# First full version of the Perceiver layer kernel: cross-attention, decayed linear attention and top-2 expert mix on hand-placed semaphores

A Trainium2 kernel in raw Bass, reviewed for correctness before it was run.

## The reference

~~~python
import numpy as np
import jax
import jax.numpy as jnp
def _softmax(x, axis=-1):
    return jax.nn.softmax(x, axis=axis)
def _gelu(x):
    return jax.nn.gelu(x, approximate=True)
def _silu(x):
    return jax.nn.silu(x)
def _sigmoid(x):
    return jax.nn.sigmoid(x)
def _layernorm(x, axis=-1, eps=1e-05):
    m = jnp.mean(x, axis=axis, keepdims=True)
    v = jnp.var(x, axis=axis, keepdims=True)
    return (x - m) / jnp.sqrt(v + eps)
def _scatter_add(tgt, idx, src, axis=0):
    return tgt.at[idx].add(src)
def _segment_sum(src, seg, n):
    return jax.ops.segment_sum(src, seg, n)
kernel_name = 'mk_perceiver_d1_seqx_r8_818b73'
def setup_inputs(seed: int=0):
    np.random.seed(seed)
    _w = jnp.asarray
    def _rec_inputs():
        import jax
        import jax.numpy as jnp
        _rk = jax.random.key(seed)
        x = -1.394e-06 + 0.9999 * jax.random.normal(jax.random.fold_in(_rk, 1), (4, 128, 128), jnp.float32)
        _lenS = 128 - jax.random.randint(jax.random.fold_in(_rk, 7), (4,), 0, max(1, 128 // 4) + 1, jnp.int32)
        _lenS2 = 2048 - jax.random.randint(jax.random.fold_in(_rk, 8), (4,), 0, max(1, 2048 // 4) + 1, jnp.int32)
        _ctx_1024P = jax.random.normal(jax.random.fold_in(_rk, 11), (4, 16, 128), jnp.float32)
        _ctx_1024c = jax.random.dirichlet(jax.random.fold_in(_rk, 511), 0.3 * jnp.ones((16,), jnp.float32), (4, 2048))
        _ctx_1024t = jnp.einsum('bsk,bkd->bsd', _ctx_1024c, _ctx_1024P)
        _ctx_1024t = _ctx_1024t * jax.lax.rsqrt(jnp.mean(jnp.square(_ctx_1024t)) + 1e-12) * 0.953939
        ctx_1024 = -0.000392918 + 0.999932 * (_ctx_1024t + 0.3 * jax.random.normal(jax.random.fold_in(_rk, 611), (4, 2048, 128), jnp.float32))
        _validS = jnp.arange(128)[None, :] < _lenS[:, None]
        _validS2 = jnp.arange(2048)[None, :] < _lenS2[:, None]
        _causal = jnp.tril(jnp.ones((128, 128), dtype=bool))
        mask_BxS2_bk0 = jnp.logical_not(jnp.broadcast_to(_validS2[:, :], (4, 2048)))
        return (x, ctx_1024, mask_BxS2_bk0)
    x, ctx_1024, mask_BxS2_bk0 = _rec_inputs()
    def _L0_xattn_setup():
        import jax, jax.numpy as jnp
        import numpy as np
        DIM = 128
        DIM_LATENT = 128
        DIM_HEAD = 64
        INNER = max(DIM, DIM_LATENT)
        HEADS = INNER // DIM_HEAD
        SCALE = DIM_HEAD ** (-0.5)
        LN_EPS = 1e-05
        RMS_EPS = 1e-08
        def layernorm(x, g, b):
            mu = jnp.mean(x, axis=-1, keepdims=True)
            var = jnp.mean(jnp.square(x - mu), axis=-1, keepdims=True)
            return (x - mu) * jax.lax.rsqrt(var + LN_EPS) * g + b
        def rmsnorm(x, gamma):
            n = jnp.linalg.norm(x, axis=-1, keepdims=True) * x.shape[-1] ** (-0.5)
            return x / jnp.maximum(n, RMS_EPS) * gamma
        key = jax.random.key(seed)
        ks = jax.random.split(key, 8)
        b, n, nl = (8, 256, 64)
        x = jax.random.normal(ks[0], (b, n, DIM), dtype=jnp.float32)
        latents = jax.random.normal(ks[1], (b, nl, DIM_LATENT), dtype=jnp.float32)
        mask = jax.random.randint(ks[2], (b, n), 0, 2).astype(bool)
        init = lambda k, shape, fan_in: jax.random.normal(k, shape, jnp.float32) * fan_in ** (-0.5)
        return {'x': x, 'latents': latents, 'mask': mask, 'ln_x_g': jnp.ones((DIM,), jnp.float32), 'ln_x_b': jnp.zeros((DIM,), jnp.float32), 'ln_l_g': jnp.ones((DIM_LATENT,), jnp.float32), 'ln_l_b': jnp.zeros((DIM_LATENT,), jnp.float32), 'q_gamma': jnp.ones((DIM_HEAD,), jnp.float32), 'k_gamma': jnp.ones((DIM_HEAD,), jnp.float32), 'W_q': init(ks[3], (DIM_LATENT, INNER), DIM_LATENT), 'W_kv': init(ks[4], (DIM, 2 * INNER), DIM), 'W_out': init(ks[5], (INNER, DIM_LATENT), INNER), 'b_out': jnp.zeros((DIM_LATENT,), jnp.float32)}
    _L0_xattn_all = _L0_xattn_setup()
    _L0_xattn_in = {k: v for k, v in _L0_xattn_all.items() if k in ('ln_x_g', 'ln_x_b', 'ln_l_g', 'ln_l_b', 'q_gamma', 'k_gamma', 'W_q', 'W_kv', 'W_out', 'b_out')}
    del _L0_xattn_all
    def _L0_attn_setup():
        import jax, jax.numpy as jnp
        import numpy as np
        DECAY = 0.99
        LR = 0.01
        def _reference_tuple_inner(x, Wk, bk, Wv, bv, Wq, bq, Wo, bo):
            B, S, D = x.shape
            M = Wk.shape[0]
            k = jnp.einsum('bsd,md->bsm', x, Wk) + bk
            v = jnp.einsum('bsd,md->bsm', x, Wv) + bv
            q = jnp.einsum('bsd,md->bsm', x, Wq) + bq
            def step(state, kvq):
                k_t, v_t, q_t = kvq
                out_t = jnp.einsum('bij,bj->bi', state, q_t)
                state = DECAY * state + LR * jnp.einsum('bi,bj->bij', v_t, k_t)
                return (state, out_t)
            state0 = jnp.zeros((B, M, M), x.dtype)
            xs = (jnp.swapaxes(k, 0, 1), jnp.swapaxes(v, 0, 1), jnp.swapaxes(q, 0, 1))
            state, outs = jax.lax.scan(step, state0, xs)
            outs = jnp.swapaxes(outs, 0, 1)
            y = jnp.einsum('bsm,dm->bsd', outs, Wo) + bo
            return (y, state)
        key = jax.random.key(seed)
        ks = jax.random.split(key, 6)
        B, S, D, M = (4, 512, 128, 128)
        sD = 1.0 / np.sqrt(D)
        sM = 1.0 / np.sqrt(M)
        return {'x': jax.random.normal(ks[0], (B, S, D), dtype=jnp.float32), 'Wk': jax.random.uniform(ks[1], (M, D), jnp.float32, -sD, sD), 'bk': jnp.zeros((M,), jnp.float32), 'Wv': jax.random.uniform(ks[2], (M, D), jnp.float32, -sD, sD), 'bv': jnp.zeros((M,), jnp.float32), 'Wq': jax.random.uniform(ks[3], (M, D), jnp.float32, -sD, sD), 'bq': jnp.zeros((M,), jnp.float32), 'Wo': jax.random.uniform(ks[4], (D, M), jnp.float32, -sM, sM), 'bo': jnp.zeros((D,), jnp.float32)}
    _L0_attn_all = _L0_attn_setup()
    _L0_attn_in = {k: v for k, v in _L0_attn_all.items() if k in ('Wk', 'bk', 'Wv', 'bv', 'Wq', 'bq', 'Wo', 'bo')}
    del _L0_attn_all
    def _L0_ffn_setup():
        import jax, jax.numpy as jnp
        import numpy as np
        D_MODEL = 128
        N_EXPERTS = 8
        TOP_K = 2
        B, S = (4, 256)
        key = jax.random.key(seed)
        k_x, k_g, k_w = jax.random.split(key, 3)
        x = jax.random.normal(k_x, (B, S, D_MODEL), dtype=jnp.float32)
        gate_w = jax.random.normal(k_g, (N_EXPERTS, D_MODEL), dtype=jnp.float32) * (1.0 / np.sqrt(D_MODEL))
        bound = float(np.sqrt(6.0 / (D_MODEL + D_MODEL)))
        weight = jax.random.uniform(k_w, (N_EXPERTS, D_MODEL, D_MODEL), dtype=jnp.float32, minval=-bound, maxval=bound)
        return {'x': x, 'gate_w': gate_w, 'weight': weight}
    _L0_ffn_all = _L0_ffn_setup()
    _L0_ffn_in = {k: v for k, v in _L0_ffn_all.items() if k in ('gate_w', 'weight')}
    del _L0_ffn_all
    return {'x': x, 'ctx_1024': ctx_1024, 'mask_BxS2_bk0': mask_BxS2_bk0, 'L0_xattn_ln_x_g': _L0_xattn_in['ln_x_g'], 'L0_xattn_ln_x_b': _L0_xattn_in['ln_x_b'], 'L0_xattn_ln_l_g': _L0_xattn_in['ln_l_g'], 'L0_xattn_ln_l_b': _L0_xattn_in['ln_l_b'], 'L0_xattn_q_gamma': _L0_xattn_in['q_gamma'], 'L0_xattn_k_gamma': _L0_xattn_in['k_gamma'], 'L0_xattn_W_q': _L0_xattn_in['W_q'], 'L0_xattn_W_kv': _L0_xattn_in['W_kv'], 'L0_xattn_W_out': _L0_xattn_in['W_out'], 'L0_xattn_b_out': _L0_xattn_in['b_out'], 'L0_attn_Wk': _L0_attn_in['Wk'], 'L0_attn_bk': _L0_attn_in['bk'], 'L0_attn_Wv': _L0_attn_in['Wv'], 'L0_attn_bv': _L0_attn_in['bv'], 'L0_attn_Wq': _L0_attn_in['Wq'], 'L0_attn_bq': _L0_attn_in['bq'], 'L0_attn_Wo': _L0_attn_in['Wo'], 'L0_attn_bo': _L0_attn_in['bo'], 'L0_ffn_gate_w': _L0_ffn_in['gate_w'], 'L0_ffn_weight': _L0_ffn_in['weight']}
def reference(x, ctx_1024, mask_BxS2_bk0, L0_xattn_ln_x_g, L0_xattn_ln_x_b, L0_xattn_ln_l_g, L0_xattn_ln_l_b, L0_xattn_q_gamma, L0_xattn_k_gamma, L0_xattn_W_q, L0_xattn_W_kv, L0_xattn_W_out, L0_xattn_b_out, L0_attn_Wk, L0_attn_bk, L0_attn_Wv, L0_attn_bv, L0_attn_Wq, L0_attn_bq, L0_attn_Wo, L0_attn_bo, L0_ffn_gate_w, L0_ffn_weight):
    import jax
    import jax.numpy as jnp
    def _L0_xattn_ref(x, latents, mask, ln_x_g, ln_x_b, ln_l_g, ln_l_b, q_gamma, k_gamma, W_q, W_kv, W_out, b_out):
        import jax, jax.numpy as jnp
        import numpy as np
        DIM = 128
        DIM_LATENT = 128
        DIM_HEAD = 64
        INNER = max(DIM, DIM_LATENT)
        HEADS = INNER // DIM_HEAD
        SCALE = DIM_HEAD ** (-0.5)
        LN_EPS = 1e-05
        RMS_EPS = 1e-08
        def layernorm(x, g, b):
            mu = jnp.mean(x, axis=-1, keepdims=True)
            var = jnp.mean(jnp.square(x - mu), axis=-1, keepdims=True)
            return (x - mu) * jax.lax.rsqrt(var + LN_EPS) * g + b
        def rmsnorm(x, gamma):
            n = jnp.linalg.norm(x, axis=-1, keepdims=True) * x.shape[-1] ** (-0.5)
            return x / jnp.maximum(n, RMS_EPS) * gamma
        b, n, _ = x.shape
        nl = latents.shape[1]
        xn = layernorm(x, ln_x_g, ln_x_b)
        ln = layernorm(latents, ln_l_g, ln_l_b)
        q = ln @ W_q
        kv = jnp.concatenate([xn @ W_kv, ln @ W_kv], axis=1)
        k, v = (kv[..., :INNER], kv[..., INNER:])
        to_heads = lambda t: t.reshape(t.shape[0], t.shape[1], HEADS, DIM_HEAD).transpose(0, 2, 1, 3)
        q, k, v = (to_heads(q), to_heads(k), to_heads(v))
        qn = rmsnorm(q, q_gamma) * SCALE
        kn = rmsnorm(k, k_gamma)
        sim = jnp.einsum('bhid,bhjd->bhij', qn, kn)
        full_mask = jnp.pad(mask, ((0, 0), (0, nl)), constant_values=True)
        neg = -jnp.finfo(sim.dtype).max
        sim = jnp.where(full_mask[:, None, None, :], sim, neg)
        attn = jax.nn.softmax(sim.astype(jnp.float32), axis=-1).astype(sim.dtype)
        out = jnp.einsum('bhij,bhjd->bhid', attn, v)
        out = out.transpose(0, 2, 1, 3).reshape(b, nl, INNER)
        return out @ W_out + b_out
    def _L0_attn_ref(x, Wk, bk, Wv, bv, Wq, bq, Wo, bo):
        import jax, jax.numpy as jnp
        import numpy as np
        DECAY = 0.99
        LR = 0.01
        def _reference_tuple_inner(x, Wk, bk, Wv, bv, Wq, bq, Wo, bo):
            B, S, D = x.shape
            M = Wk.shape[0]
            k = jnp.einsum('bsd,md->bsm', x, Wk) + bk
            v = jnp.einsum('bsd,md->bsm', x, Wv) + bv
            q = jnp.einsum('bsd,md->bsm', x, Wq) + bq
            def step(state, kvq):
                k_t, v_t, q_t = kvq
                out_t = jnp.einsum('bij,bj->bi', state, q_t)
                state = DECAY * state + LR * jnp.einsum('bi,bj->bij', v_t, k_t)
                return (state, out_t)
            state0 = jnp.zeros((B, M, M), x.dtype)
            xs = (jnp.swapaxes(k, 0, 1), jnp.swapaxes(v, 0, 1), jnp.swapaxes(q, 0, 1))
            state, outs = jax.lax.scan(step, state0, xs)
            outs = jnp.swapaxes(outs, 0, 1)
            y = jnp.einsum('bsm,dm->bsd', outs, Wo) + bo
            return (y, state)
        return _reference_tuple_inner(x, Wk, bk, Wv, bv, Wq, bq, Wo, bo)[0]
    def _L0_ffn_ref(x, gate_w, weight):
        import jax, jax.numpy as jnp
        import numpy as np
        D_MODEL = 128
        N_EXPERTS = 8
        TOP_K = 2
        B, S = (4, 256)
        logits = jnp.einsum('bsd,ed->bse', x, gate_w)
        topk_vals, topk_idx = jax.lax.top_k(logits, TOP_K)
        topk_weights = jax.nn.softmax(topk_vals, axis=-1)
        one_hot = jax.nn.one_hot(topk_idx, N_EXPERTS, dtype=x.dtype)
        weights_full = jnp.einsum('bsk,bske->bse', topk_weights, one_hot)
        expert_out = jnp.einsum('bsd,edh->bseh', x, weight)
        out = jnp.einsum('bse,bseh->bsh', weights_full, expert_out)
        return out
    x = x + _L0_xattn_ref(ctx_1024, _layernorm(x, axis=-1), mask_BxS2_bk0, L0_xattn_ln_x_g, L0_xattn_ln_x_b, L0_xattn_ln_l_g, L0_xattn_ln_l_b, L0_xattn_q_gamma, L0_xattn_k_gamma, L0_xattn_W_q, L0_xattn_W_kv, L0_xattn_W_out, L0_xattn_b_out)
    x = x + _L0_attn_ref(_layernorm(x, axis=-1), L0_attn_Wk, L0_attn_bk, L0_attn_Wv, L0_attn_bv, L0_attn_Wq, L0_attn_bq, L0_attn_Wo, L0_attn_bo)
    x = x + _L0_ffn_ref(_layernorm(x, axis=-1), L0_ffn_gate_w, L0_ffn_weight)
    return x
_drawn_inputs = setup_inputs
def setup_inputs(seed=0):
    import zlib
    import numpy as np
    out = dict(_drawn_inputs(seed))
    spreads = {'L0_xattn_ln_x_g': (1.0, 0.2),
     'L0_xattn_ln_x_b': (0.0, 0.1),
     'L0_xattn_ln_l_g': (1.0, 0.2),
     'L0_xattn_ln_l_b': (0.0, 0.1),
     'L0_xattn_q_gamma': (1.0, 0.2),
     'L0_xattn_k_gamma': (1.0, 0.2),
     'L0_xattn_b_out': (0.0, 0.1),
     'L0_attn_bk': (0.0, 0.1),
     'L0_attn_bv': (0.0, 0.1),
     'L0_attn_bq': (0.0, 0.1),
     'L0_attn_bo': (0.0, 0.1)}
    factors = {}
    for name, (base, spread) in spreads.items():
        noise = np.random.default_rng([zlib.crc32(name.encode()), seed]).standard_normal(out[name].shape)
        drawn = base * np.exp(spread * noise) if base else spread * noise
        out[name] = jnp.asarray(drawn.astype(out[name].dtype))
    for name, factor in factors.items():
        out[name] = (out[name] * factor).astype(out[name].dtype)
    return out
~~~

## The kernel

A first version; none has passed the check yet.

The kernel computes the whole layer in one launch, with one instruction stream per engine and explicit semaphores. Layer norms are folded into the projections through a centring matrix and an indicator column. The context is streamed in 16 groups through a software pipeline built on `run_steps`. Weight products such as `wproj`, `wT`, `vo`, `w2t` and `g2` are formed once on TensorE and copied out by ScalarE. The recurrent attention becomes a masked decay matrix, and the experts are mixed by top-2 weights at the end.

~~~python
from contextlib import ExitStack
import concourse.bass as bass
import numpy as np
from concourse import mybir
ALU = mybir.AluOpType
ACT = mybir.ActivationFunctionType
F32 = mybir.dt.float32
U8 = mybir.dt.uint8
U32 = mybir.dt.uint32
AX = mybir.AxisListType
P = 128
B = 4
S2 = 2048
H = 2
DH = P // H
E = 8
TG = 4
TPB = S2 // P
GPB = TPB // TG
NG = B * GPB
LN_EPS = 1e-5
SSQ_MIN = DH * 1e-16
DECAY, LR = 0.99, 0.01
FIRST = dict(g_l=(0, 1), b_l=(1, 2), g_x=(2, 3), b_x=(3, 4), ident=(4, 132), cent=(132, 260), wq=(260, 388),
             wk=(388, 516), wv=(516, 644), wout=(644, 772))
LATER = dict(decay=(0, 128), wkT=(128, 256), wvT=(256, 384), wqT=(384, 512), woT=(512, 640), gate=(640, 648))
ROWS = dict(bk=(0, 128), bv=(128, 256), bq=(256, 384), e_last=(384, 512))
BCAST = dict(b_out=(0, 128), b_o=(128, 256), q_gamma=(256, 320), k_gamma=(320, 384), iota=(384, 392))
def build(nc, x, ctx_x, mask, first, later, rows, bcast, experts, out):
    ctx = ExitStack()
    with ctx:
        def sb(name, shape, dt=F32):
            return ctx.enter_context(nc.sbuf_tensor(name, shape, dt))
        def ps(name, shape):
            return ctx.enter_context(nc.psum_tensor(name, shape, F32))
        def sem(name):
            return ctx.enter_context(nc.semaphore(name))
        w1 = sb("w1", [P, 772])
        w2 = sb("w2", [P, 648])
        w1_ = {k: w1[:, a:z] for k, (a, z) in FIRST.items()}
        w2_ = {k: w2[:, a:z] for k, (a, z) in LATER.items()}
        row = sb("row", [1, 512])
        row_ = {k: row[:, a:z] for k, (a, z) in ROWS.items()}
        bc = sb("bc", [P, 392])
        bc_ = {k: bc[:, a:z] for k, (a, z) in BCAST.items()}
        ident = w1_["ident"]
        wexp = sb("wexp", [P, E, P])
        mask8 = sb("mask8", [P, B, TPB], U8)
        maskf = sb("maskf", [P, B, TPB])
        xin = sb("xin", [P, B, P])
        xres = sb("xres", [P, B, P])
        xmid = sb("xmid", [P, B, P])
        xctx = sb("xctx", [P, GPB, TG, P])
        zt = sb("zt", [P, GPB, TG, P])
        zT = sb("zT", [P, 2, TG, P])
        ksq = sb("ksq", [P, TG * P])
        sims = sb("sims", [P, 2, TG * H, P])
        prob = sb("prob", [P, GPB, TG, H * P])
        amat = sb("amat", [P, 2, P])
        wproj = sb("wproj", [P, 3, P])
        wT = sb("wT", [P, 2, 2, P])
        vo = sb("vo", [P, 2, H, P + 1])
        gam = sb("gam", [P, H, DH])
        zl = sb("zl", [P, B, P])
        zlT = sb("zlT", [P, B, P])
        qksq = sb("qksq", [P, 2, B * P])
        qn = sb("qn", [P, B * H, DH])
        qg = sb("qg", [P, B, P])
        qT = sb("qT", [P, B, P])
        qw = sb("qw", [P, 2, B, H, P])
        siml = sb("siml", [P, B * H, P])
        probl = sb("probl", [P, B, H * P])
        y = sb("y", [P, 2, B, H, P])
        bst = sb("bst", [P, TG, 6])
        stt = sb("stt", [P, 6, TG])
        nb = sb("nb", [P, 12])
        nl = sb("nl", [P, 12])
        ny = sb("ny", [P, 12])
        nt = sb("nt", [P, 2, 12])
        nr = sb("nr", [P, 2, 12])
        rs = sb("rs", [P, 2, TG])
        nm = sb("nm", [P, 2, TG])
        mk = sb("mk", [P, 2, TG])
        qnb = sb("qnb", [P, 16])
        qnl = sb("qnl", [P, 16])
        qny = sb("qny", [P, 16])
        qnt = sb("qnt", [P, 2, 16])
        qnr = sb("qnr", [P, 16])
        w2t = sb("w2t", [P, 3, P])
        g2 = sb("g2", [P, 2, P])
        zT2 = sb("zT2", [P, B, P])
        uT = sb("uT", [P, B, P])
        att = sb("att", [P, B, P])
        v2 = sb("v2", [P, B, P])
        den = sb("den", [P, B, H])
        xl3 = sb("xl3", [P, B, P])
        zT3 = sb("zT3", [P, B, P])
        logit = sb("logit", [P, B, E])
        top = sb("top", [P, B, 8])
        topi = sb("topi", [P, B, 8], U32)
        topf = sb("topf", [P, B, 2])
        dif = sb("dif", [P, B])
        ex = sb("ex", [P, B])
        wt2 = sb("wt2", [P, B, 2])
        ex1 = sb("ex1", [P, B])
        we0 = sb("we0", [P, B, E])
        we = sb("we", [P, B, E])
        acc = sb("acc", [P, B, 2, P])
        pT = ps("pT", [P, TG, P])
        pK = [ps(f"pK{i}", [P, TG * P]) for i in range(2)]
        pS = [ps(f"pS{i}", [P, TG * H, P]) for i in range(2)]
        pY = ps("pY", [P, 512])
        SA, SB_ = pS[0][:, 0:4, :], pS[0][:, 4:8, :]
        SC, SD = pS[1][:, 0:4, :], pS[1][:, 4:8, :]
        s_x = sem("s_x_loaded")
        s_w1 = sem("s_first_weights_loaded")
        s_bc = sem("s_vectors_loaded")
        s_w2 = sem("s_later_weights_loaded")
        s_mask = sem("s_mask_loaded")
        s_exp_w = sem("s_expert_weights_loaded")
        s_ctx = [sem(f"s_context_loaded{i}") for i in range(GPB)]
        s_out = sem("s_out_stored")
        dv = sem("s_vector_step")
        s_maskf = sem("s_mask_float")
        s_amat = sem("s_a_ready")
        s_lnin = sem("s_latent_variance")
        s_lnout = sem("s_latent_rsqrt")
        s_zl = sem("s_latents_normalised")
        s_pe0 = sem("s_weight_products")
        s_wcopy = sem("s_weight_products_copied")
        s_lT = sem("s_latents_transposed")
        s_lTc = sem("s_latents_transposed_copied")
        s_qk = sem("s_q_and_k_of_latents")
        s_qksq = sem("s_q_and_k_squared")
        s_qnb = sem("s_q_and_k_sums")
        s_qny = sem("s_q_and_k_rsqrt")
        s_qg = sem("s_q_scaled")
        s_qT = sem("s_q_transposed")
        s_qTc = sem("s_q_transposed_copied")
        s_qw = sem("s_qw_product")
        s_qwc = sem("s_qw_copied")
        s_siml = sem("s_latent_scores")
        s_simlc = sem("s_latent_scores_scaled")
        s_probl = sem("s_latent_probs")
        s_yl = sem("s_latent_sums")
        s_ylc = sem("s_latent_sums_copied")
        s_lns = sem("s_group_scale_ready")
        s_z = sem("s_group_normalised")
        s_T = sem("s_group_transposed")
        s_Tc = sem("s_group_transposed_copied")
        s_K = sem("s_group_keys")
        s_Ksq = sem("s_group_keys_squared")
        s_nb = sem("s_group_sums_ready")
        s_ny = sem("s_group_rsqrt")
        s_S = sem("s_group_scores")
        s_Sc = sem("s_group_scores_scaled")
        s_P = sem("s_group_probs")
        s_PV = sem("s_group_summed")
        s_Y = sem("s_batch_sums_copied")
        s_t = {n: sem("s_tail_" + n) for n in
               ("o", "var1", "rsq1", "z2", "T2", "T2c", "u", "uc", "sv", "att", "v2", "y2", "var2", "rsq2",
                "z3", "T3", "T3c", "logit", "dif", "exp", "e", "acc")}
        block = ctx.enter_context(nc.Block())
        def has(b, i, k):
            return not isinstance(b, int) or 0 <= GPB * b + i + k < NG
        def run_steps(eng, step):
            for i in range(GPB):
                step(-1, i)
            with eng.Fori(0, B - 1) as b:
                for i in range(GPB):
                    step(b, i)
            for i in range(GPB):
                step(B - 1, i)
        @block.sync
        def _(sp):
            sp.dma_start(xin[:], x.rearrange("b s d -> s b d")).then_inc(s_x, 16)
            sp.dma_start(w1[:], first).then_inc(s_w1, 16)
            src = ctx_x.rearrange("b (p j t) d -> j p b (t d)", p=P, j=GPB)
            def load(b, i):
                if isinstance(b, int) and b < 0:
                    pass
                else:
                    sp.wait_ge(s_z, (TG + 1) * (GPB * b + i + 1))
                sp.dma_start(xctx[:, i, :, :].rearrange("p t d -> p (t d)"),
                             src[i, :, bass.ds(b + 1, 1), :].rearrange("p b n -> p (b n)")).then_inc(s_ctx[i], 16)
            for i in range(GPB):
                load(-1, i)
            sp.dma_start(w2[:], later).then_inc(s_w2, 16)
            with sp.Fori(0, B - 1) as b:
                for i in range(GPB):
                    load(b, i)
            sp.dma_start(wexp[:], experts.rearrange("e d h -> d e h")).then_inc(s_exp_w, 16)
            sp.wait_ge(s_t["acc"], B)
            sp.dma_start(out.rearrange("b s d -> s b d"), xmid[:]).then_inc(s_out, 16)
            sp.wait_ge(s_out, 16)
        @block.gpsimd
        def _(pool):
            pool.dma_start(mask8[:], mask.rearrange("b (p t) -> p b t", p=P)).then_inc(s_mask, 16)
            def step(b, i):
                if has(b, i, 4):
                    g4 = GPB * b + i + 4
                    pool.wait_ge(s_lns, g4 + 1)
                    if not (isinstance(b, int) and b < 0):
                        pool.wait_ge(s_PV, g4 + 1)
                    pool.wait_ge(s_mask, 16)
                    for t in range(TG):
                        nc.gpsimd.tensor_scalar(zt[:, i, t, 0:P - 1], xctx[:, i, t, 0:P - 1], rs[:, i % 2, t:t + 1],
                                                nm[:, i % 2, t:t + 1], ALU.mult, ALU.add).then_inc(s_z, 1)
                    nc.gpsimd.tensor_copy(zt[:, i, :, P - 1], mk[:, i % 2, :]).then_inc(s_z, 1)
            run_steps(pool, step)
        @block.scalar
        def _(act):
            act.dma_start(bc[:], bcast.partition_broadcast(P)).then_inc(s_bc, 16)
            act.dma_start(row[:], rows).then_inc(s_bc, 16)
            def rsqrt_guess(src, mid, dst, ready, done, n):
                act.wait_ge(ready, n)
                nc.scalar.activation(mid, src, ACT.Ln).then_inc(done, 1)
                act.wait_ge(done, 2 * n - 1)
                nc.scalar.activation(dst, mid, ACT.Exp, scale=-0.5).then_inc(done, 1)
            def copy(dst, src, ready, n, done):
                act.wait_ge(ready, n)
                nc.scalar.copy(dst, src).then_inc(done, 1)
            rsqrt_guess(qnb[:, 0:B], qnl[:, 0:B], qny[:, 0:B], s_lnin, s_lnout, 1)
            rsqrt_guess(qnb[:, 4:4 + B], qnl[:, 4:4 + B], qny[:, 4:4 + B], s_lnin, s_lnout, 2)
            copy(wproj[:], SA[:, 0:3, :], s_pe0, 1, s_wcopy)
            copy(wT[:].rearrange("p a b d -> p (a b) d"), SB_, s_pe0, 2, s_wcopy)
            copy(zlT[:], pT[:], s_lT, 1, s_lTc)
            for n in range(2):
                act.wait_ge(s_qk, n + 1)
                nc.scalar.activation(qksq[:, n, :], pK[n][:], ACT.Square).then_inc(s_qksq, 1)
            copy(vo[:].rearrange("p a h d -> p (a h) d")[:, :, 0:P], SC, s_pe0, 3, s_wcopy)
            rsqrt_guess(qnb[:], qnl[:], qny[:], s_qnb, s_qny, 1)
            copy(qT[:], pT[:], s_qT, 1, s_qTc)
            for n in range(2 * H):
                copy(qw[:, n // H, :, n % H, :], [SA, SB_, SC, SD][n], s_qw, n + 1, s_qwc)
            copy(w2t[:], pK[0][:, 0:3 * P].rearrange("p (a d) -> p a d", a=3), s_pe0, 4, s_wcopy)
            copy(g2[:], pK[1][:, 0:2 * P].rearrange("p (a d) -> p a d", a=2), s_pe0, 5, s_wcopy)
            act.wait_ge(s_simlc, 1)
            nc.scalar.activation(probl[:].rearrange("p b n -> p (b n)"), siml[:].rearrange("p a n -> p (a n)"),
                                 ACT.Exp).then_inc(s_probl, 1)
            copy(y[:, 0].rearrange("p b h n -> p (b h) n"), pS[1][:], s_yl, 1, s_ylc)
            def step(b, i):
                g = GPB * b + i
                if has(b, i, 2):
                    act.wait_ge(s_K, g + 3)
                    if not (isinstance(b, int) and g + 2 < 1):
                        act.wait_ge(s_nb, g + 4)
                    nc.scalar.activation(ksq[:], pK[i % 2][:], ACT.Square).then_inc(s_Ksq, 1)
                if has(b, i, 1):
                    k = (i + 1) % GPB
                    act.wait_ge(s_Sc, g + 2)
                    act.wait_ge(s_PV, g + 2)
                    nc.scalar.activation(prob[:, k].rearrange("p t n -> p (t n)"),
                                         sims[:, k % 2].rearrange("p a n -> p (a n)"), ACT.Exp).then_inc(s_P, 1)
                if has(b, i, 2) or has(b, i, 4):
                    lo, hi = (0 if has(b, i, 2) else 8), (12 if has(b, i, 4) else 8)
                    n = g + 5
                    act.wait_ge(s_nb, n)
                    nc.scalar.activation(nl[:, lo:hi], nb[:, lo:hi], ACT.Ln).then_inc(s_ny, 1)
                    act.wait_ge(s_ny, 2 * n - 1)
                    nc.scalar.activation(ny[:, lo:hi], nl[:, lo:hi], ACT.Exp, scale=-0.5).then_inc(s_ny, 1)
                if has(b, i, 0) and i == GPB - 1:
                    act.wait_ge(s_PV, GPB + g + 1)
                    nc.scalar.copy(y[:, 1].rearrange("p b h n -> p b (h n)")[:, bass.ds(b, 1), :]
                                   .rearrange("p o n -> p (o n)"), pY[:, 0:H * P]).then_inc(s_Y, 1)
                if has(b, i, 3):
                    act.wait_ge(s_T, g + 4)
                    nc.scalar.copy(zT[:, (i + 1) % 2], pT[:]).then_inc(s_Tc, 1)
            run_steps(act, step)
            rsqrt_guess(qnb[:, 0:B], qnl[:, 0:B], qny[:, 0:B], s_t["var1"], s_t["rsq1"], 1)
            copy(zT2[:], pT[:], s_t["T2"], 1, s_t["T2c"])
            copy(uT[:].rearrange("p b s -> p (b s)"), pK[0][:], s_t["u"], 1, s_t["uc"])
            copy(v2[:].rearrange("p b s -> p (b s)"), pK[1][:], s_t["sv"], 2, s_t["v2"])
            rsqrt_guess(qnb[:, 0:B], qnl[:, 0:B], qny[:, 0:B], s_t["var2"], s_t["rsq2"], 1)
            copy(zT3[:], pT[:], s_t["T3"], 1, s_t["T3c"])
            act.wait_ge(s_t["dif"], 1)
            nc.scalar.activation(ex[:], dif[:], ACT.Exp).then_inc(s_t["exp"], 1)
        @block.tensor
        def _(pe):
            mm = nc.tensor.matmul
            pe.sem_inc(s_PV, GPB)
            pe.wait_ge(s_amat, 2)
            pe.wait_ge(s_w1, 16)
            mm(SA[:, 0, :], amat[:, 0, :], w1_["wq"])
            mm(SA[:, 1, :], amat[:, 0, :], w1_["wk"])
            mm(SA[:, 2, :], amat[:, 1, :], w1_["wk"]).then_inc(s_pe0, 1)
            am = amat[:].rearrange("p a d -> p (a d)")
            mm(SB_[:, 0:2, :].rearrange("p a d -> p (a d)"), w1_["wk"], am)
            mm(SB_[:, 2:4, :].rearrange("p a d -> p (a d)"), w1_["wv"], am).then_inc(s_pe0, 1)
            pe.wait_ge(s_zl, 2)
            for b in range(B):
                last = nc.tensor.transpose(pT[:, b, :], zl[:, b, :], ident)
            last.then_inc(s_lT, 1)
            pe.wait_ge(s_wcopy, 1)
            pe.wait_ge(s_lTc, 1)
            for n in range(2):
                for b in range(B):
                    last = mm(pK[n][:, b * P:(b + 1) * P], zlT[:, b, :], wproj[:, n, :])
                last.then_inc(s_qk, 1)
            pe.wait_ge(s_wcopy, 2)
            for a in range(2):
                for h in range(H):
                    r = slice(h * DH, (h + 1) * DH)
                    last = mm([SC, SD][h][:, a, :], wT[r, 1, a, :], w1_["wout"][r, :])
            last.then_inc(s_pe0, 1)
            pe.wait_ge(s_qg, 1)
            for b in range(B):
                last = nc.tensor.transpose(pT[:, b, :], qg[:, b, :], ident)
            last.then_inc(s_qT, 1)
            pe.wait_ge(s_qTc, 1)
            pe.wait_ge(s_wcopy, 4)
            for n in range(2 * H):
                a, h = n // H, n % H
                r = slice(h * DH, (h + 1) * DH)
                mm([SA, SB_, SC, SD][n].rearrange("p b d -> p (b d)"), wT[r, 0, a, :],
                   qT[r, :, :].rearrange("p b d -> p (b d)")).then_inc(s_qw, 1)
            pe.wait_ge(s_w2, 16)
            pe.wait_ge(s_bc, 32)
            pe.wait_ge(s_qg, 1)
            pe.wait_ge(s_qksq, 2)
            for n, (w, o) in enumerate((("wkT", "bk"), ("wvT", "bv"), ("wqT", "bq"))):
                mm(pK[0][:, n * P:(n + 1) * P], w2_[w], w1_["cent"], start=True, stop=False)
                last = mm(pK[0][:, n * P:(n + 1) * P], row_[o], row_["e_last"], start=False, stop=True)
            last.then_inc(s_pe0, 1)
            pe.wait_ge(s_wcopy, 5)
            mm(pK[1][:, 0:P], w2t[:, 2, :], w2t[:, 0, :])
            mm(pK[1][:, P:2 * P], w2t[:, 1, :], w2_["woT"]).then_inc(s_pe0, 1)
            pe.wait_ge(s_qwc, 4)
            for b in range(B):
                last = mm(pS[0][:, 2 * b:2 * b + 2, :].rearrange("p h n -> p (h n)"), zlT[:, b, :],
                          qw[:, 0, b].rearrange("p h n -> p (h n)"))
            last.then_inc(s_siml, 1)
            pe.wait_ge(s_probl, 1)
            for b in range(B):
                last = mm(pS[1][:, 2 * b:2 * b + 2, :].rearrange("p h n -> p (h n)"), zl[:, b, :], probl[:, b, :])
            last.then_inc(s_yl, 1)
            pe.wait_ge(s_ylc, 1)
            pe.wait_ge(s_wcopy, 6)
            def step(b, i):
                g = GPB * b + i
                if has(b, i, 0):
                    pe.wait_ge(s_P, g + 1)
                    if i == 0 and not (isinstance(b, int) and b == 0):
                        pe.wait_ge(s_Y, b)
                    for t in range(TG):
                        last = mm(pY[:, 0:H * P], zt[:, i, t, :], prob[:, i, t, :],
                                  start=(i == 0 and t == 0), stop=(i == GPB - 1 and t == TG - 1))
                    last.then_inc(s_PV, 1)
                if has(b, i, 2):
                    k = i % 2
                    pe.wait_ge(s_Tc, g + 3)
                    if not (isinstance(b, int) and g + 2 < 2):
                        pe.wait_ge(s_Ksq, g + 1)
                    for t in range(TG):
                        last = mm(pK[k][:, t * P:(t + 1) * P], zT[:, k, t, :], wproj[:, 2, :])
                    last.then_inc(s_K, 1)
                    if not (isinstance(b, int) and g + 2 < 2):
                        pe.wait_ge(s_Sc, g + 1)
                    q = qw[:, 1].rearrange("p b h n -> p b (h n)")[:, bass.ds(b + (i + 2) // GPB, 1), :]\
                        .rearrange("p o n -> p (o n)")
                    for t in range(TG):
                        last = mm(pS[k][:, 2 * t:2 * t + 2, :].rearrange("p h n -> p (h n)"), zT[:, k, t, :], q)
                    last.then_inc(s_S, 1)
                if has(b, i, 3):
                    pe.wait_ge(s_z, (TG + 1) * (g + 4))
                    if not (isinstance(b, int) and g + 3 < 1):
                        pe.wait_ge(s_Tc, g + 3)
                    for t in range(TG):
                        last = nc.tensor.transpose(pT[:, t, :], zt[:, (i + 3) % GPB, t, :], ident)
                    last.then_inc(s_T, 1)
            run_steps(pe, step)
            bank = [pK[0][:, :], pK[1][:, :], SA.rearrange("p a n -> p (a n)"), SB_.rearrange("p a n -> p (a n)")]
            pe.wait_ge(s_Y, B)
            pe.wait_ge(s_Ksq, NG)
            pe.wait_ge(s_Sc, NG)
            for b in range(B):
                for h in range(H):
                    o = bank[b][:, h * (P + 1):(h + 1) * (P + 1)]
                    mm(o, y[:, 0, b, h, :], vo[:, 0, h, :], start=True, stop=False)
                    last = mm(o, y[:, 1, b, h, :], vo[:, 1, h, :], start=False, stop=True)
                last.then_inc(s_t["o"], 1)
            pe.wait_ge(s_t["z2"], 2)
            for b in range(B):
                last = nc.tensor.transpose(pT[:, b, :], zl[:, b, :], ident)
            last.then_inc(s_t["T2"], 1)
            pe.wait_ge(s_t["T2c"], 1)
            mm(pK[0][:], g2[:, 0, :], zT2[:].rearrange("p b s -> p (b s)")).then_inc(s_t["u"], 1)
            pe.wait_ge(s_t["uc"], 1)
            for b in range(B):
                last = mm(pS[0][:, b, :], zT2[:, b, :], uT[:, b, :])
            last.then_inc(s_t["sv"], 1)
            for b in range(B):
                last = mm(pK[1][:, b * P:(b + 1) * P], zT2[:, b, :], g2[:, 1, :])
            last.then_inc(s_t["sv"], 1)
            pe.wait_ge(s_t["att"], 1)
            pe.wait_ge(s_t["v2"], 1)
            for b in range(B):
                last = mm(pS[1][:, b, :], att[:, b, :], v2[:, b, :])
            last.then_inc(s_t["y2"], 1)
            pe.wait_ge(s_t["z3"], 1)
            for b in range(B):
                last = nc.tensor.transpose(pT[:, b, :], xl3[:, b, :], ident)
            last.then_inc(s_t["T3"], 1)
            pe.wait_ge(s_t["T3c"], 1)
            for b in range(B):
                last = mm(pY[:, b * E:(b + 1) * E], zT3[:, b, :], w2_["gate"])
            last.then_inc(s_t["logit"], 1)
            pe.wait_ge(s_exp_w, 16)
            for b in range(B):
                if b >= 2:
                    pe.wait_ge(s_t["acc"], b - 1)
                for k in range(2):
                    last = mm(pS[b % 2][:, 4 * k:4 * k + 4, :].rearrange("p e h -> p (e h)"), zT3[:, b, :],
                              wexp[:, 4 * k:4 * k + 4, :].rearrange("p e h -> p (e h)"))
                last.then_inc(s_t["e"], 1)
        @block.vector
        def _(dve):
            v = nc.vector
            chain = [0]
            def link(ins):
                chain[0] += 1
                ins.then_inc(dv, 1)
                dve.wait_ge(dv, chain[0])
            def ln_terms(src, tmp, var, ln):
                for t in range(TG):
                    last = v.bn_stats(bst[:, t, :], src[:, t, :])
                ln(last)
                v.tensor_tensor(tmp[:, 0], bst[:, :, 1], bst[:, :, 4], ALU.add)
                ln(v.tensor_tensor(tmp[:, 1], bst[:, :, 1], bst[:, :, 4], ALU.subtract))
                v.scalar_tensor_tensor(tmp[:, 2], bst[:, :, 2], LN_EPS * P, bst[:, :, 5], ALU.add, ALU.add)
                ln(v.scalar_tensor_tensor(tmp[:, 3], tmp[:, 1], 0.25, tmp[:, 1], ALU.mult, ALU.mult))
                return v.scalar_tensor_tensor(var, tmp[:, 2], 1.0 / P, tmp[:, 3], ALU.mult, ALU.add)
            def newton(val, guess, tmp, dst, ln):
                ln(v.tensor_tensor(tmp[:, 0], guess, guess, ALU.mult))
                ln(v.scalar_tensor_tensor(tmp[:, 1], tmp[:, 0], -0.5, val, ALU.mult, ALU.mult))
                return v.scalar_tensor_tensor(dst, tmp[:, 1], 1.5, guess, ALU.add, ALU.mult)
            dve.wait_ge(s_w1, 16)
            for a, n in enumerate("lx"):
                link(v.tensor_scalar(amat[:, a, :], w1_["cent"], w1_["g_" + n], None, ALU.mult))
                v.tensor_copy(amat[:, a, P - 1:P], w1_["b_" + n]).then_inc(s_amat, 1)
                v.tensor_copy(vo[:, a, :, P], ident[:, P - 1:P].to_broadcast([P, H]))
            dve.wait_ge(s_x, 16)
            ln_terms(xin, stt[:, 0:4], qnb[:, 0:B], link).then_inc(s_lnin, 1)
            dve.wait_ge(s_lnin, 1)
            dve.wait_ge(s_lnout, 2)
            link(newton(qnb[:, 0:B], qny[:, 0:B], qnt[:, :, 0:B], qnr[:, 0:B], link))
            link(v.tensor_tensor(stt[:, 4], qnr[:, 0:B], qnr[:, 0:B], ALU.mult))
            v.tensor_scalar(qnb[:, 4:4 + B], stt[:, 4], -LN_EPS, 1.0 + LN_EPS, ALU.mult, ALU.add).then_inc(s_lnin, 1)
            dve.wait_ge(s_lnout, 4)
            dve.wait_ge(s_lnin, 2)
            link(newton(qnb[:, 4:4 + B], qny[:, 4:4 + B], qnt[:, :, 4:4 + B], qnr[:, 4:4 + B], link))
            link(v.tensor_tensor(stt[:, 5], qnr[:, 0:B], qnr[:, 4:4 + B], ALU.mult))
            link(v.scalar_tensor_tensor(stt[:, 4], stt[:, 0], -0.5, stt[:, 5], ALU.mult, ALU.mult))
            def normalise(dst, src, scale, offset, done):
                for b in range(B):
                    last = v.tensor_scalar(dst[:, b, :], src[:, b, :], scale[:, b:b + 1], offset[:, b:b + 1],
                                           ALU.mult, ALU.add)
                last.then_inc(done, 1)
            normalise(zl, xin, stt[:, 5], stt[:, 4], s_zl)
            dve.wait_ge(s_zl, 1)
            v.memset(zl[:, :, P - 1], 1.0).then_inc(s_zl, 1)
            dve.wait_ge(s_bc, 32)
            v.tensor_tensor(xres[:], xin[:], bc_["b_out"].rearrange("p (o d) -> p o d", o=1).to_broadcast([P, B, P]), ALU.add)
            link(v.scalar_tensor_tensor(gam[:], bc_["q_gamma"].rearrange("p (o d) -> p o d", o=1).to_broadcast([P, H, DH]),
                                   float(DH) ** 0.5,
                                   bc_["k_gamma"].rearrange("p (o d) -> p o d", o=1).to_broadcast([P, H, DH]),
                                   ALU.mult, ALU.mult))
            dve.wait_ge(s_mask, 16)
            v.tensor_copy(maskf[:], mask8[:]).then_inc(s_maskf, 1)
            dve.wait_ge(s_maskf, 1)
            dve.wait_ge(s_qksq, 2)
            link(v.tensor_reduce(qnb[:], qksq[:].rearrange("p a (n d) -> p (a n) d", d=DH), AX.X, ALU.add))
            v.tensor_scalar(qnb[:], qnb[:], SSQ_MIN, None, ALU.max).then_inc(s_qnb, 1)
            dve.wait_ge(s_qnb, 1)
            dve.wait_ge(s_qny, 2)
            link(newton(qnb[:], qny[:], qnt[:], qnr[:], link))
            link(v.tensor_tensor(qn[:], pK[0][:].rearrange("p (n d) -> p n d", d=DH),
                                 qnr[:, 0:8].rearrange("p (n o) -> p n o", o=1).to_broadcast([P, B * H, DH]), ALU.mult))
            v.tensor_tensor(qg[:], qn[:].rearrange("p (b h) d -> p b (h d)", b=B),
                            gam[:].rearrange("p (o h) d -> p o (h d)", o=1).to_broadcast([P, B, P]), ALU.mult)\
                .then_inc(s_qg, 1)
            dve.wait_ge(s_siml, 1)
            v.tensor_tensor(siml[:], pS[0][:],
                            qnr[:, 8:16].rearrange("p (n o) -> p n o", o=1).to_broadcast([P, B * H, P]), ALU.mult)\
                .then_inc(s_simlc, 1)
            base = chain[0]
            links = [0]
            LINKS = 10
            def step(b, i):
                g = GPB * b + i
                n = [0]
                def ln(ins):
                    n[0] += 1
                    ins.then_inc(dv, 1)
                    dve.wait_ge(dv, base + LINKS * (g + 4) + n[0])
                lns, keys = has(b, i, 4), has(b, i, 2)
                first_step = isinstance(b, int) and g == -4
                if lns:
                    dve.wait_ge(s_ctx[i], 16 * (b + 2))
                    if not first_step:
                        dve.wait_ge(s_ny, 2 * (g + 4))
                    last = ln_terms(xctx[:, i], stt[:, 0:4], nb[:, 8:12], ln)
                    if not keys:
                        last.then_inc(s_nb, 1)
                    else:
                        ln(last)
                if keys:
                    dve.wait_ge(s_Ksq, g + 3)
                    ln(v.tensor_reduce(nb[:, 0:8], ksq[:].rearrange("p (n d) -> p n d", d=DH), AX.X, ALU.add))
                    v.tensor_scalar(nb[:, 0:8], nb[:, 0:8], SSQ_MIN, None, ALU.max).then_inc(s_nb, 1)
                if lns or keys:
                    lo, hi = (0 if keys else 8), (12 if lns else 8)
                    dve.wait_ge(s_ny, 2 * (g + 5))
                    dve.wait_ge(s_nb, g + 5)
                    ln(newton(nb[:, lo:hi], ny[:, lo:hi], nt[:, :, lo:hi], nr[:, i % 2, lo:hi], ln))
                if lns:
                    if not (isinstance(b, int) and g + 4 < 2):
                        dve.wait_ge(s_z, (TG + 1) * (g + 3))
                    mg = maskf[:, bass.ds(b + 1, 1), i * TG:(i + 1) * TG].rearrange("p o t -> p (o t)")
                    v.tensor_copy(mk[:, i % 2, :], mg)
                    ln(v.tensor_tensor(rs[:, i % 2, :], nr[:, i % 2, 8:12], mg, ALU.mult))
                    v.scalar_tensor_tensor(nm[:, i % 2, :], stt[:, 0], -0.5, rs[:, i % 2, :], ALU.mult, ALU.mult)\
                        .then_inc(s_lns, 1)
                if keys:
                    dve.wait_ge(s_S, g + 3)
                    if not (isinstance(b, int) and g + 2 < 2):
                        dve.wait_ge(s_P, g + 1)
                    v.tensor_tensor(sims[:, i % 2], pS[i % 2][:],
                                    nr[:, i % 2, 0:8].rearrange("p (n o) -> p n o", o=1).to_broadcast([P, TG * H, P]),
                                    ALU.mult).then_inc(s_Sc, 1)
                assert n[0] <= LINKS
                dve.sem_inc(dv, LINKS - n[0])
            run_steps(dve, step)
            chain[0] = base + LINKS * (NG + 4)
            bank = [pK[0][:, :], pK[1][:, :], SA.rearrange("p a n -> p (a n)"), SB_.rearrange("p a n -> p (a n)")]
            for b in range(B):
                dve.wait_ge(s_t["o"], b + 1)
                o = bank[b][:, 0:H * (P + 1)].rearrange("p (h n) -> p h n", h=H)
                link(v.reciprocal(den[:, b, :], o[:, :, P]))
                link(v.scalar_tensor_tensor(xmid[:, b, :], o[:, 0, 0:P], den[:, b, 0:1], xres[:, b, :], ALU.mult, ALU.add))
                link(v.scalar_tensor_tensor(xres[:, b, :], o[:, 1, 0:P], den[:, b, 1:2], xmid[:, b, :], ALU.mult, ALU.add))
            def layer_norm(src, dst, var_sem, rsq_sem, done):
                ln_terms(src, stt[:, 0:4], qnb[:, 0:B], link).then_inc(var_sem, 1)
                dve.wait_ge(var_sem, 1)
                dve.wait_ge(rsq_sem, 2)
                link(newton(qnb[:, 0:B], qny[:, 0:B], qnt[:, :, 0:B], qnr[:, 0:B], link))
                link(v.scalar_tensor_tensor(stt[:, 4], stt[:, 0], -0.5, qnr[:, 0:B], ALU.mult, ALU.mult))
                normalise(dst, src, qnr, stt[:, 4], done)
            layer_norm(xres, zl, s_t["var1"], s_t["rsq1"], s_t["z2"])
            dve.wait_ge(s_t["z2"], 1)
            v.memset(zl[:, :, P - 1], 1.0).then_inc(s_t["z2"], 1)
            link(v.tensor_tensor(xmid[:], xres[:], bc_["b_o"].rearrange("p (o d) -> p o d", o=1).to_broadcast([P, B, P]), ALU.add))
            dve.wait_ge(s_t["sv"], 1)
            v.tensor_tensor(att[:], pS[0][:, 0:B, :],
                            w2_["decay"].rearrange("p (o d) -> p o d", o=1).to_broadcast([P, B, P]), ALU.mult)\
                .then_inc(s_t["att"], 1)
            dve.wait_ge(s_t["y2"], 1)
            link(v.tensor_tensor(xres[:], xmid[:], pS[1][:, 0:B, :], ALU.add))
            layer_norm(xres, xl3, s_t["var2"], s_t["rsq2"], s_t["z3"])
            dve.wait_ge(s_t["logit"], 1)
            link(v.tensor_copy(logit[:], pY[:, 0:B * E].rearrange("p (b e) -> p b e", b=B)))
            for b in range(B):
                last = v.max(top[:, b, :], logit[:, b, :])
            link(last)
            for b in range(B):
                v.max_index(topi[:, b, :], top[:, b, :], logit[:, b, :])
            v.tensor_tensor(dif[:], top[:, :, 1], top[:, :, 0], ALU.subtract).then_inc(s_t["dif"], 1)
            link(v.tensor_copy(topf[:], topi[:, :, 0:2]))
            dve.wait_ge(s_t["exp"], 1)
            link(v.tensor_scalar(ex1[:], ex[:], 1.0, None, ALU.add))
            link(v.reciprocal(wt2[:, :, 0], ex1[:]))
            link(v.tensor_tensor(wt2[:, :, 1], ex[:], wt2[:, :, 0], ALU.mult))
            for b in range(B):
                v.tensor_scalar(we0[:, b, :], bc_["iota"], topf[:, b, 0:1], wt2[:, b, 0:1], ALU.is_equal, ALU.mult)
                last = v.tensor_scalar(we[:, b, :], bc_["iota"], topf[:, b, 1:2], wt2[:, b, 1:2], ALU.is_equal, ALU.mult)
            link(last)
            link(v.tensor_tensor(we[:], we[:], we0[:], ALU.add))
            for b in range(B):
                dve.wait_ge(s_t["e"], b + 1)
                src = xres[:, b, :]
                for e in range(E):
                    dst = xmid[:, b, :] if e == E - 1 else acc[:, b, e % 2, :]
                    last = v.scalar_tensor_tensor(dst, pS[b % 2][:, e, :], we[:, b, e:e + 1], src, ALU.mult, ALU.add)
                    if e < E - 1:
                        link(last)
                    src = dst
                last.then_inc(s_t["acc"], 1)
def kernel(**inputs):
    import concourse.bacc as bacc
    from concourse.bass_utils import run_bass_kernel_spmd as run
    a = {k.replace("L0_", ""): np.ascontiguousarray(v) for k, v in inputs.items()}
    eye = np.eye(P, dtype=np.float32)
    cent = eye.copy()
    cent[P - 1, :] = -1.0
    cent[:, P - 1] = 0.0
    t = np.arange(P)
    lag = t[None, :] - 1 - t[:, None]
    decay = np.where(lag >= 0, LR * DECAY ** np.maximum(lag, 0).astype(np.float64), 0.0).astype(np.float32)
    e_last = eye[P - 1]
    wkv = a["xattn_W_kv"]
    first = np.concatenate([a["xattn_ln_l_g"][:, None], a["xattn_ln_l_b"][:, None], a["xattn_ln_x_g"][:, None],
                            a["xattn_ln_x_b"][:, None], eye, cent, a["xattn_W_q"], wkv, a["xattn_W_out"]], axis=1)
    later = np.concatenate([decay, a["attn_Wk"].T, a["attn_Wv"].T, a["attn_Wq"].T, a["attn_Wo"].T,
                            a["ffn_gate_w"].T], axis=1)
    rows = np.concatenate([a["attn_bk"], a["attn_bv"], a["attn_bq"], e_last])[None]
    bcast = np.concatenate([a["xattn_b_out"], a["attn_bo"], a["xattn_q_gamma"], a["xattn_k_gamma"],
                            np.arange(E, dtype=np.float32)])
    arrays = {"x": a["x"], "ctx": a["ctx_1024"], "mask": a["mask_BxS2_bk0"], "first": first,
              "later": later, "rows": rows, "bcast": bcast, "experts": a["ffn_weight"]}
    arrays = {k: np.ascontiguousarray(v) for k, v in arrays.items()}
    nc = bacc.Bacc("TRN2", target_bir_lowering=False, num_devices=1)
    args = [nc.dram_tensor(k, v.shape, mybir.dt.from_np(v.dtype), kind="ExternalInput").ap() for k, v in arrays.items()]
    out = nc.dram_tensor("out", (B, P, P), F32, kind="ExternalOutput").ap()
    build(nc, *args, out)
    return run(nc, [arrays], core_ids=[0]).results[0]["out"]
~~~

## The check

The check is the build for the chip, then a run in the instruction-level simulator with its race detector on. The run must end, and the outputs must be finite and agree with the reference within bounds. The ways it can end:

A. it passes
B. a data race: two accesses to the same memory (SBUF, PSUM or DRAM) that nothing orders, a PSUM bank conflict among them
C. a semaphore race: a wait that different increments can meet, or an increment or clear that is not ordered with a wait and can change what the wait sees
D. deadlock or hang: instructions wait on each other for ever, whether the build finds the cycle, the simulator stops, or the run times out
E. NaN or inf turns up in an output or on the way
F. wrong values: finite, but they differ from the reference by more than the check allows
G. a read of memory that was never written or still holds another tile's data, or an access out of bounds
H. the build refuses the kernel: no space, an operand or instruction that the hardware rules do not allow, or a check of the builder such as low-precision accumulation
I. the chip stops the program with an error

## The review, before the run

**Highest risk: the `vo` hand-over in the prologue.**
- TensorE writes `mm([SC, SD][h][:, a, :], wT[r, 1, a, :], w1_["wout"][r, :])`. Head 0 lands in `SC[:, 0:2]` and head 1 in `SD[:, 0:2]`. Putting the two row groups in separate banks is sound, since the Trainium skill's PSUM page says matmuls from different row tiles into one bank and quadrant collide.
- ScalarE reads the result with `copy(vo[:].rearrange("p a h d -> p (a h) d")[:, :, 0:P], SC, s_pe0, 3, s_wcopy)`. `SC` is `pS[1][:, 0:4, :]`, so the copy takes blocks 0 to 3 of that bank and nothing from `SD`.
- Nothing has written `SC[:, 2:4]` by then. Earlier matmuls touch only `SA[:, 0:3]`, all of `SB_`, `pT` and `pK`; the `qw` products fill `SC` later. Half of this read is never-written PSUM, which the simulator holds as NaN.
- Block 1 is also misplaced: it holds a=1, h=0 but goes to `vo` slot a=0, h=1.

**The same place, counted through `s_wcopy`.**
- The increments in ScalarE order are `wproj` 1, `wT` 2, `vo` 3, `w2t` 4, `g2` 5.
- TensorE waits for 1, 2, 4, 5 and 6. The wait `pe.wait_ge(s_wcopy, 4)` stands before the `qw` products.
- The fourth increment is the `w2t` copy, which waits for `s_pe0` 4, and TensorE issues that only after `qw`. ScalarE itself stops earlier, at `s_qw` 1. If the run gets past the NaN read, it hangs here with `s_wcopy` at 3.
- The waits fit two `vo` copies, one per head; the code has one.

**Which shows first.** The `vo` copy is reachable. Its predecessors need `s_lnin` 1 and 2, `s_pe0` 1 and 2, `s_lT` 1 and `s_qk` 2, and all of these are met. The bad read therefore executes before the hang can be established. It may be reported as an unwritten read or as NaN. If neither is trapped during the run, the hang is what appears.

**Checked and found safe.**
- Capacity: PSUM is 1 + 2 + 4 + 1 = 8 banks; SBUF is well under the limit.
- Layer-norm terms: `(M2e+M2o)/128 + eps + d²/4` is the right variance, and `1+eps-eps·r²` is right for the second norm of the latents.
- Folded projections: `cent` with `g`, and `b` in column 127, reproduces the affine norm from a z whose last entry is 1.
- Score scale: `float(DH) ** 0.5` times both gammas equals the reference's RMS norms times `SCALE`.
- Mask: the reference keeps True positions; a masked row has zero z and a zero indicator, so it adds nothing to sum or denominator.
- `s_z` rises by 5 per group. The context reload waits `(TG + 1) * (GPB * b + i + 1)`, so the earlier reader has finished.
- `s_PV` starts at 4; `pool.wait_ge(s_PV, g4 + 1)` means group g4-4 has finished with `zt`.
- `s_ctx[i]` reaches 16·(b+2) exactly when batch b+1 has landed.
- `dv`: a full step links 9 times, `lns` alone 7, `keys` alone 4, and neither 0. `sem_inc` pads each to 10.
- `s_ny` gains two per active step, matching `2 * (g + 5)`.
- `s_bc` is shared by two DMAs, but every wait asks for 32.
- Prologue bank use: `SA` is read while `SB_` is written, and `pK[0]` while `pK[1]` is written; these are different banks.
- `pY` uses `start` only on the first of its 16 matmuls per batch, and `s_Y` guards its reuse.

**Smaller doubts.** The boolean mask is loaded into a uint8 tile, which depends on the dtype mapping. Loop-variable semaphore waits depend on builder support.

The place that deserves the least trust is the single `copy(vo..., SC, ...)` against the two-bank write and the `s_wcopy` waits of 4, 5 and 6.

Chances: A 1%, B 2%, C 1%, D 29%, E 24%, F 1%, G 38%, H 3%, I 1%.

Forecast: G.

## The result

The version read memory that it had not written, or went out of bounds.

~~~text
RuntimeError: Attempt to read data for psum tensor pS1 (id: 5) accessed memory that's partially uninitialized
~~~

## The repair

A later version passed the same check. Against the failing version:

~~~diff
--- before.py
+++ after.py
@@ -146,6 +146,7 @@
         s_ylc = sem("s_latent_sums_copied")
         s_lns = sem("s_group_scale_ready")
         s_z = sem("s_group_normalised")
+        s_slot = sem("s_slot_free_for_pool")
         s_T = sem("s_group_transposed")
         s_Tc = sem("s_group_transposed_copied")
         s_K = sem("s_group_keys")
@@ -199,10 +200,11 @@
             def step(b, i):
                 if has(b, i, 4):
                     g4 = GPB * b + i + 4
+                    pool.wait_ge(s_mask, 16)
                     pool.wait_ge(s_lns, g4 + 1)
                     if not (isinstance(b, int) and b < 0):
                         pool.wait_ge(s_PV, g4 + 1)
-                    pool.wait_ge(s_mask, 16)
+                    pool.sem_inc(s_slot, 1)
                     for t in range(TG):
                         nc.gpsimd.tensor_scalar(zt[:, i, t, 0:P - 1], xctx[:, i, t, 0:P - 1], rs[:, i % 2, t:t + 1],
                                                 nm[:, i % 2, t:t + 1], ALU.mult, ALU.add).then_inc(s_z, 1)
@@ -228,7 +230,8 @@
             for n in range(2):
                 act.wait_ge(s_qk, n + 1)
                 nc.scalar.activation(qksq[:, n, :], pK[n][:], ACT.Square).then_inc(s_qksq, 1)
-            copy(vo[:].rearrange("p a h d -> p (a h) d")[:, :, 0:P], SC, s_pe0, 3, s_wcopy)
+            for h in range(H):
+                copy(vo[:, :, h, 0:P], [SC, SD][h][:, 0:2, :], s_pe0, 3, s_wcopy)
             rsqrt_guess(qnb[:], qnl[:], qny[:], s_qnb, s_qny, 1)
             copy(qT[:], pT[:], s_qT, 1, s_qTc)
             for n in range(2 * H):
@@ -563,7 +566,8 @@
                 last = v.max(top[:, b, :], logit[:, b, :])
             link(last)
             for b in range(B):
-                v.max_index(topi[:, b, :], top[:, b, :], logit[:, b, :])
+                last = v.max_index(topi[:, b, :], top[:, b, :], logit[:, b, :])
+            link(last)
             v.tensor_tensor(dif[:], top[:, :, 1], top[:, :, 0], ALU.subtract).then_inc(s_t["dif"], 1)
             link(v.tensor_copy(topf[:], topi[:, :, 0:2]))
             dve.wait_ge(s_t["exp"], 1)
~~~

## Which parts matter

Each of these was run through the same check:

- the repair without its part at lines 202 to 202 (from `pool.wait_ge(s_lns, g4 + 1)`) of the failing version: passed the check
- the repair without its part at lines 205 to 205 (from `pool.wait_ge(s_mask, 16)`) of the failing version: passed the check
- only the part of the repair at lines 231 to 231 (from `copy(vo[:].rearrange("p a h d -> p (a h) d")[:, :, 0:P], SC, s_pe0, 3,`) of the failing version: failed with a data race ("RaceCondition: Single-core race (core 0) / READ(topi) without proper synchronization with prior op WRITE(topi) which is DVE instruction #391, but this READ is only synchronized with DVE instructions through #390. / Prior Instruction I-1392 : DVE MaxIndex wait:S[s_vector_step]>=250 out=[dt.uint32@topi_set:[[32, 128], [1, 8]]] in=[dt.float32@top_set:[[32, 128], [1, 8]], dt.float32@logit_set:[[32, 128], [1, 8]]] ")
- the repair without its part at lines 566 to 566 (from `v.max_index(topi[:, b, :], top[:, b, :], logit[:, b, :])`) of the failing version: failed with a data race ("RaceCondition: Single-core race (core 0) / READ(topi) without proper synchronization with prior op WRITE(topi) which is DVE instruction #391, but this READ is only synchronized with DVE instructions through #390. / Prior Instruction I-1400 : DVE MaxIndex wait:S[s_vector_step]>=250 out=[dt.uint32@topi_set:[[32, 128], [1, 8]]] in=[dt.float32@top_set:[[32, 128], [1, 8]], dt.float32@logit_set:[[32, 128], [1, 8]]] ")
- only the part of the repair at lines 149 to 149 (from `s_T = sem("s_group_transposed")`) of the failing version: read memory that it had not written, or went out of bounds, as before
- only the part of the repair at lines 202 to 202 (from `pool.wait_ge(s_lns, g4 + 1)`) of the failing version: read memory that it had not written, or went out of bounds, as before

## Why

**The fault.** TensorE forms the output product in two banks, one per head:

`last = mm([SC, SD][h][:, a, :], wT[r, 1, a, :], w1_["wout"][r, :])`

With `a` and `h` each 0 or 1, head 0 fills `SC[:, 0:2, :]` and head 1 fills `SD[:, 0:2, :]`. As `SC` is `pS[1][:, 0:4, :]` and `SD` is `pS[1][:, 4:8, :]`, blocks 0, 1, 4 and 5 of `pS1` are written.

ScalarE then takes all four blocks from one place:

`copy(vo[:].rearrange("p a h d -> p (a h) d")[:, :, 0:P], SC, s_pe0, 3, s_wcopy)`

That reads blocks 0 to 3. Blocks 2 and 3 have never been written: the matmuls issued before this point go to `SA`, `SB_`, `pT` and `pK`.

No timing can fill them first. The `qw` products, the next writers of `SC`, stand behind `pe.wait_ge(s_wcopy, 4)`, and this copy makes only the third increment of `s_wcopy`. So the read is partly uninitialised in every run, and the tool names `pS1` as "partially uninitialized".

**Two more consequences of the same line, not run on their own.**
- The layout is wrong. Block 1 holds a=1, h=0, but flat slot 1 of `(a h)` is a=0, h=1.
- The count is one short. In TensorE's order `pe.wait_ge(s_wcopy, 4)` comes before the `qw` products, and these before the `w2t` products that raise `s_pe0` to 4. In ScalarE's order the `qw` copies come before the `w2t` copy, which would make the fourth `s_wcopy` increment. TensorE would wait for the `w2t` copy, which sits behind ScalarE's wait for `s_qw` 1, which TensorE raises only after its own wait. The run stopped at the read before this could show.

**What removes it.** The part at line 231 makes one copy per head, `copy(vo[:, :, h, 0:P], [SC, SD][h][:, 0:2, :], s_pe0, 3, s_wcopy)`. It reads exactly the written blocks, puts `a` and `h` in the right slots, and raises `s_wcopy` twice. The `vo` copies are now increments 3 and 4, `w2t` 5 and `g2` 6, which match TensorE's waits of 4, 5 and 6. The semaphore increment for `s_pe0` 3 rides on the last of the four matmuls, which covers both banks. This is a cure. With this part alone the run got past both the read and the place of the expected hang, and stopped later at a race.

**A second fault, hidden by the first.** With only line 231 repaired, the check reported `READ(topi)` without synchronisation with a `MaxIndex`. In the failing version the loop of `v.max_index(topi[:, b, :], ...)` has no `link`. `link(v.tensor_copy(topf[:], topi[:, :, 0:2]))` then reads `topi` with no wait that covers the writer the message names. The part at line 566 keeps the last `max_index` and adds `link(last)`. The repair without it fails with the same race, so this part is needed too. No run took line 231 alone out of the repair, but by the code the bad read would remain without it.

**What has nothing to do with it.** The repair passes without its part at line 202 (the earlier `s_mask` wait), and passes without its part at line 205 (the `sem_inc` on `s_slot`). Alone, the parts at lines 149 and 202 leave the failure as before. Lines 231 and 566 together, without the other three, were not run.

**Not settled.** No run shows the hang or the wrong layout separately. Nor does a run show whether the race would ever have changed `topi`.

## On a chip

Yes, by the code, though not run: after the bad copy TensorE would wait for `s_wcopy` 4 for ever, so the program would hang. The read itself would raise no alarm but return whatever was left there, since the Trainium skill's PSUM page states that nothing resets PSUM data within a process. The later `topi` race is less certain to do harm, because its VectorE page says one intervening VectorE instruction removed the measured stale reads, and the `dif` subtraction stands between the last `max_index` and the reader.

## The review in hindsight

The review named the right line and the right letter. The deciding step was listing which blocks of `pS[1]` had a writer: "Nothing has written `SC[:, 2:4]` by then." It then showed that the copy is reachable, so the read comes before the hang that it had also counted out through `s_wcopy`. Its remark that the waits "fit two `vo` copies, one per head" is what the repair did.

One real flaw remains. The safe list closes `dv` with "a full step links 9 times, `lns` alone 7, `keys` alone 4", which checks the counts of the pipelined step but not whether each VectorE result in the tail is waited for before VectorE reads it. The `max_index` loop has no `link` and no semaphore, while the `tensor_copy` into `topf` reads `topi` two lines later. Reading the tail line by line would have shown this before any run. The review gave B 2%; the race does not come first, but a repair of the named line alone still failed on it.

## What to carry to other kernels

When a product is split over several PSUM banks, list the blocks each matmul writes and compare them with the blocks each copy reads; a copy as large as the whole product but taken from one bank reads blocks that the product did not write, which here nothing had written. Count the copies against the later waits on their semaphore too, since a missing copy leaves the counts short. On one engine, check that every result is waited for before the same engine reads it, in the tail as well as in the main loop: the first failure can hide a second one.
